# A change to a kernel

A Trainium2 kernel in raw Bass. Each change is traced through the code before it is run; then its result is given, and at the end why.

## The inputs

The reference program's inputs, by name, type and shape:

~~~text
x: float32 [8, 256, 256]
ctx_1024: float32 [8, 256, 256]
L0_attn_Wqkv: float32 [768, 256]
L0_attn_bqkv: float32 [768]
L0_attn_Wo: float32 [256, 256]
L0_attn_bo: float32 [256]
L0_xattn_Wq: float32 [256, 256]
L0_xattn_bq: float32 [256]
L0_xattn_Wk: float32 [256, 256]
L0_xattn_bk: float32 [256]
L0_xattn_Wv: float32 [256, 256]
L0_xattn_bv: float32 [256]
L0_xattn_gamma: float32 [256]
L0_xattn_beta: float32 [256]
L0_ffn_w_router: float32 [256, 8]
L0_ffn_wi: float32 [8, 256, 1024]
L0_ffn_wo: float32 [8, 1024, 256]
~~~

## The kernel

This version passes the check below. Parts that the changes do not touch are left out, as marked.

~~~python
from contextlib import ExitStack
import concourse.bass as bass
from concourse import mybir
F32 = mybir.dt.float32
BF16 = mybir.dt.bfloat16
U32 = mybir.dt.uint32
ALU = mybir.AluOpType
ACT = mybir.ActivationFunctionType
AX = mybir.AxisListType.X
P = 128
B, T, D = 8, 256, 256
H, HD, WIN = 16, 16, 64
C = D // P
HC = H // C
QT = T // P
NT = B * QT
G = H // 4
# ... lines 18 to 20 left out
KR = 6 * HD
MR = 3
KEYS0 = {"s": 192, "c": 256}
JOBS = 3 * G
E, TOPK, CAP, F = 8, 2, 160, 1024
GROUPS = 2
GB = B // GROUPS
GT = NT // GROUPS
# ... lines 29 to 31 left out
NG = E * TOPK * GT
# ... lines 33 to 36 left out
BAD = 4096.0
NEG = -3.0e38
EPS = 1e-5
UNITS = [("s", 0), ("s", 1), ("s", 2), ("s", 3), ("c", 0), ("s", 4), ("c", 1), ("s", 5), ("c", 2), ("s", 6), ("c", 3), ("s", 7),
         ("c", 4), ("c", 5), ("c", 6), ("c", 7)]
UNIT_OF = {u: k for k, u in enumerate(UNITS)}
PAIRS = 4
TOK = 3
X1S = 4
WSLOTS = 4
XES = 5
# ... lines 48 to 54 stand in the diff
    return JOBS * k + (2 if k >= 4 else 0)
def in_order():
    plan = []
    def add(slot, name, k, n=0):
        plan.append((slot, len(plan), name, k, n))
    for k, (layer, b) in enumerate(UNITS):
        n0 = first_slot(k)
# ... lines 62 to 74 stand in the diff
            for at, name in ((-19, "KC"), (-18, "CK"), (-11.5, "XC"), (-10.2, "QC"), (-9.2, "SC"), (10, "VC"),
                             (33.3, "FQ"), (34.4, "R1"), (35.2, "L1"), (36.4, "R2"), (37.2, "L2"), (38, "XS"), (38.5, "XR"), (40, "RT")):
# ... lines 77 to 87 stand in the diff
        add(at, "LD", i)
    for i in range(CLEARS):
        add(44 + 5 * i, "CL", i)
    for n in range(GROUPS):
        end = first_slot(UNIT_OF[("c", (n + 1) * GB - 1)]) + 41
        for at, name in ((0, "GA"), (1, "GP"), (2, "GC"), (3, "GD")):
            add(end + at, name, n)
        for i in range(TOPK * GT):
            add(end + 3.1 + 0.75 * i, "GS", n, i)
    begin = [195, 203, 210]
    while len(begin) < len(PASSES) + 1:
# ... lines 99 to 113 left out
    for c in range(GB):
        add(begin[E] + 4.2 + 0.1 * c, "FL", 0, c)
        for at, name in ((2.6, "FM"), (2.8, "FR"), (4.5, "FF"), (4.6, "FN"), (4.9, "FS")):
            add(begin[E + 1 + c] + at, name, 0, c)
        add(begin[-1] + 1.6 + 0.01 * c, "FL", 1, c)
        for at, name in ((0, "FM"), (0.1, "FR"), (1.3, "FF"), (1.4, "FN"), (1.5, "FS")):
            add(begin[-1] + 2 + c + at, name, 1, c)
    return [seg[2:] for seg in sorted(plan)]
PLAN = in_order()
WORK_SEGS = ("QS", "KS", "VS", "KC", "XC", "QC", "VC", "FQ", "XR", "RT", "MT", "YA", "YB", "Y2", "WO", "GP", "XT", "H0", "H1", "H2", "EY")
WB = 3
# ... lines 125 to 130 left out
def attention_and_experts(nc: bass.Bass, a, out):
    with ExitStack() as ctx:
        def sb(name, shape, dt=F32):
            return ctx.enter_context(nc.sbuf_tensor(name, shape, dt))
        def sem(name):
            return ctx.enter_context(nc.semaphore(name))
        def sems(name, n):
            return [sem(f"{name}{i}") for i in range(n)]
# ... lines 139 to 154 left out
        ws = sb("ws", [P, C, 3 * D])
        woT = sb("woT", [P, C, D])
        wc = {n: sb(f"w{n}_c", [P, C, D]) for n in "qkv"}
        bias = sb("bias", [P, 4 * C])
        rows = sb("rows", [P, 5, D])
        bv = {"s": rows[:, 0, :], "c": rows[:, 1, :]}
        bo, gamma, beta = (rows[:, i, :] for i in (2, 3, 4))
        wr = sb("wr", [P, C, 8])
        xres = sb("xres", [P, NT, ROW])
        xT = sb("xT", [P, TOK, C, T])
        cT = sb("cT", [P, TOK, C, T])
        fq = sb("fq", [P, X1S, C, T])
        fk = sb("fk", [P, C, T])
        resq = sb("resq", [P, C, T])
        res_sk = sb("res_sk", [P, C, T])
        resk = sb("resk", [P, C, T])
        parts = {k: sb(f"parts_{k}", [P, 2, 3, C, T], BF16) for k in "qk"}
        PAIR_U = H * T
        arena = sb("arena", [P, PAIRS * PAIR_U])
        stack = {}
        for i in range(PAIRS):
            for n, side in enumerate("qk"):
                at = i * PAIR_U + n * PAIR_U // 2
                stack[side, i] = arena[:, at:at + PAIR_U // 2].bitcast(BF16).rearrange("p (h t) -> p h t", h=H)
        vone = {layer: sb(f"v_{layer}", [P, 2, QT, H, 32]) for layer in "sc"}
        negm = sb("negm", [P, 2, QT, H])
        rm = sb("rm", [P, QT, H])
        mp = sb("mp", [P, 2, QT, P], BF16)
        mT = sb("mT", [MR * H, 2, T], BF16)
        probs = sb("probs", [P, 2, 4, 384])
        yT = sb("yT", [P, G, T])
        rec = sb("rec", [P, QT, H])
        ynat = {layer: sb(f"ynat_{layer}", [P, QT, D]) for layer in "sc"}
        yn_T = sb("yn_T", [P, C, T])
        x1_T = sb("x1_T", [P, C, T])
        x2_T = sb("x2_T", [P, C, T])
        r = {layer: sb(f"r_{layer}", [P, QT, D]) for layer in "sc"}
        stats = {layer: sb(f"stats_{layer}", [P, QT, 6]) for layer in "sc"}
        mv = {layer: sb(f"mv_{layer}", [P, QT, 2]) for layer in "sc"}
        rstd = {layer: sb(f"rstd_{layer}", [P, QT]) for layer in "sc"}
        lnv = {layer: sb(f"lnv_{layer}", [P, QT]) for layer in "sc"}
        newton = sb("newton", [P, QT])
        eps = sb("eps", [P, 1])
        x1 = sb("x1", [P, X1S, QT, D])
# ... lines 199 to 205 stand in the diff
        top, topi, diff, expd = (ranked[:, i, :, :] for i in range(4))
        topi = topi.bitcast(U32)
        esum = sb("esum", [P, NT])
        gates = sb("gates", [P, NT, TOPK])
        idxf = sb("idxf", [P, NT, TOPK])
        choice = sb("choice", [P, GROUPS, NG], BF16)
        before = sb("before", [P, NG])
        pos = sb("pos", [P, GROUPS, TOPK * GT])
        slot = sb("slot", [P, GROUPS, TOPK * GT])
        late = sb("late", [P, GROUPS, TOPK * GT])
        put = sb("put", [P, GROUPS * TOPK * GT], U32)
# ... lines 217 to 223 left out
        for i in range(WSLOTS):
            at = i * PAIR_U
            wi.append(arena[:, at:at + C * F].rearrange("p (c n) -> p c n", c=C))
            wo.append(arena[:, at + C * F:at + PAIR_U].rearrange("p (c n) -> p c n", c=FC))
        hT = [flat(xT, "s c t")[:, 0:FC * CAP].rearrange("p (f t) -> p f t", f=FC), flat(ws, "c n")[:, 0:FC * CAP].rearrange("p (f t) -> p f t", f=FC)]
        xe = [flat(vone["s"], "s t h d")[:, i * 2 * ROW:(i + 1) * 2 * ROW].rearrange("p (t d) -> p t d", t=2) for i in range(3)]
        xe += [flat(parts["q"], "s n c t").bitcast(F32)[:, i * 2 * ROW:(i + 1) * 2 * ROW].rearrange("p (t d) -> p t d", t=2) for i in range(2)]
        xeT = [flat(tile, "c t")[:, 0:C * CAP].rearrange("p (c t) -> p c t", c=C) for tile in (woT, yn_T)]
        ye = [r["s"], ynat["s"]]
        old_ctx = flat(cT, "s c t")
        last_stats = old_ctx[:, 0:NT * 6].rearrange("p (t s) -> p t s", s=6)
        last_mv = old_ctx[:, NT * 6:NT * 8].rearrange("p (t s) -> p t s", s=2)
        last_rstd, last_log, last_newton, last_shift = (old_ctx[:, NT * i:NT * (i + 1)] for i in (8, 9, 10, 11))
        x_dram = nc.dram_tensor("expert_x", [E * GROUPS * CAP, ROW], F32).ap()
        y_dram = nc.dram_tensor("token_y", [TOKENS + P + P // 4, D], F32).ap()
        ws_in = sems("ws_in", 2); bias_in = sem("bias_in"); w_s_v_in = sem("w_s_v_in"); bv_in = sem("bv_in"); rows_in = sem("rows_in"); w_s_o_in = sem("w_s_o_in")
# ... lines 240 to 246 stand in the diff
        byk_full = sems("byk_full", 2); exp_ready = sem("exp_ready")
        pv_full = sem("pv_full"); yT_ready = sem("yT_ready")
        part0 = {side: sem(f"part0_{side}") for side in "qk"}
        split = {side: sem(f"split_{side}") for side in "qk"}
        stacked = {side: sems(f"stacked_{side}", PAIRS) for side in "qk"}
        v_sum = sem("v_sum"); v_ready = sem("v_ready")
        mp_ready = sem("mp_ready"); m_rows = sems("m_rows", 2)
        xb_ready = sem("xb_ready"); ynat_ready = sem("ynat_ready")
        x1_ready = sem("x1_ready"); x1b_ready = sem("x1b_ready"); x2_ready = sem("x2_ready")
        var_ready = {n: sem(f"var_ready_{n}") for n in ("s", "c", "out")}
        lnv_ready = {n: sem(f"lnv_ready_{n}") for n in ("s", "c", "out")}
        rstd_ready = {n: sem(f"rstd_ready_{n}") for n in ("s", "c", "out")}
        dve_seq = sem("dve_seq"); pool_seq = sem("pool_seq")
        routed = sem("routed"); gates_ready = sem("gates_ready"); diff_ready = sem("diff_ready"); expd_ready = sem("expd_ready")
        choice_ready = sem("choice_ready"); ids_ready = sem("ids_ready")
        x2_stored = sem("x2_stored"); numbered = sem("numbered"); pool_cols = sem("pool_cols"); shift_ready = sem("shift_ready"); targets = sem("targets")
# ... lines 263 to 265 left out
        out_ready = sem("out_ready"); out_stored = sem("out_stored")
        def wait(eng, semaphore, value):
            if value > 0:
                eng.wait_ge(semaphore, value)
# ... lines 270 to 273 left out
        def emptied(eng, name, k):
            b, n = WORK_TURN[name, k]
            eng.wait_ge(work_free[b], n + 1)
# ... lines 277 to 282 left out
                f = handlers.get(name)
                if f is not None:
                    layer, b = UNITS[k]
                    f(k, n, layer, b)
        def x_T(b):
            return xT[:, X_SLOT[b], :, :] if X_SLOT[b] < TOK else cT[:, TOK - 1, :, :]
        block = ctx.enter_context(nc.Block())
        @block.sync
        def _(sp):
            sp.dma_start(ws[:, :, 0:D], a["w_s_qk"][:, :, 0:D]).then_inc(ws_in[0], 16)
            sp.dma_start(xT[:, 0, :, :], a["x_T"][0]).then_inc(x_in[0], 16)
# ... lines 294 to 327 stand in the diff
            def XL(k, n, layer, b):
                wait(sp, xb_ready, b - 1)
                sp.dma_start(xres[:, b * QT:(b + 1) * QT, 0:D], a["x"][b].rearrange("(t p) d -> p t d", p=P)).then_inc(xres_in[b % 2], 16)
            def CL(i, n, layer, b):
                if i == 0:
                    sp.wait_ge(zeros_ready, 1)
                sp.dma_start(x_dram.rearrange("(p n) d -> p (n d)", p=P)[:, i * FILL:(i + 1) * FILL], no_rows).then_inc(cleared, 16)
            def LX(k, n, layer, b):
                computed(sp, "VS", UNIT_OF["s", X_BEFORE[b]])
                sp.dma_start(x_T(b), a["x_T"][b]).then_inc(x_in[X_SLOT[b]], 16)
            def LC(k, n, layer, b):
                if b == 2:
                    computed(sp, "VS", UNIT_OF["s", 3])
                else:
                    computed(sp, "VC", UNIT_OF["c", b - TOK])
                sp.dma_start(cT[:, b % TOK, :, :], a["ctx_T"][b]).then_inc(c_in[b % TOK], 16)
            def stack_side(side, k):
                if k >= PAIRS:
                    last_t(sp, k - PAIRS)
                sp.wait_ge(split[side], k + 1)
                for i, part in enumerate(Q_SLOTS if side == "q" else K_SLOTS):
                    sp.dma_start(stack[side, k % PAIRS][i * HD:(i + 1) * HD, :, :], parts[side][:, k % 2, part, :, :])\
                        .then_inc(stacked[side][k % PAIRS], 16)
            def side_q(k, n, layer, b):
                stack_side("q", k)
# ... lines 353 to 362 stand in the diff
                if x == 0:
                    sp.wait_ge(pv_full, G * UNIT_OF["s", B - 1] + G)
                if x % E == 0:
                    for k in range(TOPK):
                        for half in range(2):
                            sp.wait_ge(put_done[k][half], GT // 2 * 16 * (n + 1))
                if x == 3:
                    for k in (14, 15):
                        sp.wait_ge(stacked["q"][k % PAIRS], SIDE * (k // PAIRS + 1))
                if x >= XES:
# ... lines 373 to 375 left out
                sp.dma_start(xe[x % XES][:, 1, :], x_dram[row + P:row + CAP, :].unsqueeze(0).broadcast_to([P // REST, REST, ROW]))\
# ... lines 377 to 392 left out
            walk({"LD": LD, "XL": XL, "CL": CL, "LX": LX, "LC": LC, "SQ": side_q, "SC": side_q, "SK": side_k, "CK": side_k, "MT": MT, "EL": EL, "XS": XS, "FL": FL, "FS": FS})
            sp.wait_ge(out_stored, 16 * B)
        @block.tensor
        def _(pe):
            def work_job(name, k, emit):
                b, n = WORK_TURN[name, k]
                wait(pe, work_free[b], n)
# ... lines 400 to 404 left out
            def by_feature(bank, w, m0, tokens):
                for m in range(C):
                    for c in range(C):
                        last = nc.tensor.matmul(bank[:, m * T:(m + 1) * T], w[:, c, m0 + m * P:m0 + (m + 1) * P], tokens[:, c, :],
                                                start=(c == 0), stop=(c == C - 1))
                return last
            def by_token(bank, w, n0, tokens):
                for t in range(QT):
                    for c in range(C):
                        last = nc.tensor.matmul(bank[:, t * D:(t + 1) * D], tokens[:, c, t * P:(t + 1) * P], w[:, c, n0:n0 + D],
                                                start=(c == 0), stop=(c == C - 1))
                return last
            def QS(k, n, layer, b):
                if b == 0:
                    pe.wait_ge(ws_in[0], 16)
                pe.wait_ge(x_in[X_SLOT[b]], 16 * X_TURN[b])
                work_job("QS", k, lambda bank: by_feature(bank, ws, 0, x_T(b)))
            def KS(k, n, layer, b):
                if b == 0:
                    pe.wait_ge(ws_in[1], 16)
                work_job("KS", k, lambda bank: by_feature(bank, ws, D, x_T(b)))
            def VS(k, n, layer, b):
                if b == 0:
                    pe.wait_ge(w_s_v_in, 16)
                work_job("VS", k, lambda bank: by_token(bank, ws, 2 * D, x_T(b)))
            def KC(k, n, layer, b):
                if b == 0:
                    pe.wait_ge(wc_in["k"], 16)
                pe.wait_ge(c_in[b % TOK], 16 * (b // TOK + 1))
                work_job("KC", k, lambda bank: by_feature(bank, wc["k"], 0, cT[:, b % TOK, :, :]))
            def VC(k, n, layer, b):
                if b == 0:
                    pe.wait_ge(wc_in["v"], 16)
                work_job("VC", k, lambda bank: by_token(bank, wc["v"], 0, cT[:, b % TOK, :, :]))
# ... lines 439 to 442 left out
            def QC(k, n, layer, b):
                if b == 0:
                    pe.wait_ge(wc_in["q"], 16)
                emptied(pe, "XC", k)
                work_job("QC", k, lambda bank: by_feature(bank, wc["q"], 0, x1_T))
            def bank_scores(bank, mask, heads, w, at, emit_pair):
                mw = mask.shape[2]
                nc.tensor.matmul(bank[:, 0:heads * w].rearrange("p (h t) -> p h t", t=w)[:, :, at:at + mw], identb[:, :],
                                 mask[:, :, :].broadcast_to([P, heads, mw]), start=True, stop=False, skip_group_check=True)
                for i in range(heads):
                    lhsT, rhs = emit_pair(i)
                    last = nc.tensor.matmul(bank[:, i * w:(i + 1) * w], lhsT, rhs, start=False, stop=(i == heads - 1), skip_group_check=True)
                return last
            def N(k, j, layer, b):
                q, ks = stack["q", k % PAIRS], stack["k", k % PAIRS]
                if j == 0:
                    if k == 0:
                        pe.wait_ge(ident_ready, 1)
                        pe.wait_ge(masks_ready, 1)
                    pe.wait_ge(stacked["q"][k % PAIRS], SIDE * (k // PAIRS + 1))
                    pe.wait_ge(stacked["k"][k % PAIRS], SIDE * (k // PAIRS + 1))
                job = JOBS * k + j
                wait(pe, nat_free[job % 2], job // 2)
                g, i = divmod(j, 3)
                bank = nat[job % 2]
                if i == 0:
                    h0 = 4 * g
                    last = bank_scores(bank, mq0[layer], 4, P, 0, lambda h: (q[0:KR, h0 + h, 0:P], ks[0:KR, h0 + h, 0:P]))
                else:
                    h0, w = 4 * g + 2 * (i - 1), KEYS0[layer]
                    last = bank_scores(bank, mq1[layer], 2, w, w - mq1[layer].shape[2],
                                       lambda h: (q[0:KR, h0 + h, P:T], ks[0:KR, h0 + h, T - w:T]))
                last.then_inc(nat_full[job % 2], 1)
            def MT(k, n, layer, b):
                pe.wait_ge(mp_ready, k + 1)
                def emit(bank):
                    o = bank[:, :].bitcast(BF16)
                    for t in range(QT):
                        last = nc.tensor.transpose(o[:, t * P:(t + 1) * P], mp[:, k % 2, t, :], identb[:, :])
                    return last
                work_job("MT", k, emit)
# ... lines 484 to 490 stand in the diff
                wait(pe, exp_ready, job - 1)
                g, i = divmod(j, 3)
                bank = byk[job % 2]
                if i < 2:
                    h0, w = 4 * g + 2 * i, KEYS0[layer]
                    last = bank_scores(bank, mk0[layer], 2, w, 0, lambda h: (ks[0:KR + MR, h0 + h, 0:P], q[0:KR + MR, h0 + h, 0:w]))
                else:
                    h0 = 4 * g
                    last = bank_scores(bank, mk1[layer], 4, P, 0, lambda h: (ks[0:KR + MR, h0 + h, P:T], q[0:KR + MR, h0 + h, P:T]))
                last.then_inc(byk_full[job % 2], 1)
            def PV(k, g, layer, b):
                pe.wait_ge(exp_ready, JOBS * k + 3 * g + 3)
                if g == 0:
                    if layer == "s":
                        emptied(pe, "VS", k)
                    else:
                        pe.wait_ge(v_ready, b + 1)
                if g % 2 == 0:
                    wait(pe, yT_ready, (G * k + g) // 2)
                o = (g % 2) * T
                for kt in range(QT):
                    for j in range(4):
                        cols, src = ((0, KEYS0[layer]), (0, KEYS0[layer])) if kt == 0 else ((P, T), (256, 384))
                        last = nc.tensor.matmul(pv[32 * j:32 * j + 32, o + cols[0]:o + cols[1]], vone[layer][:, b % 2, kt, 4 * g + j, :],
                                                probs[:, g % 2, j, src[0]:src[1]], start=(kt == 0), stop=(kt == QT - 1),
                                                skip_group_check=True)
# ... lines 517 to 529 left out
            def WO(k, n, layer, b):
                if b == 0:
                    pe.wait_ge(w_s_o_in, 16)
                emptied(pe, "Y2", k)
                work_job("WO", k, lambda bank: by_token(bank, woT, 0, yn_T))
# ... lines 535 to 538 left out
            def RT(k, n, layer, b):
                if b == 0:
                    pe.wait_ge(wr_in, 16)
                emptied(pe, "XR", k)
                def emit(bank):
                    for t in range(QT):
                        for c in range(C):
                            last = nc.tensor.matmul(bank[:, t * 8:(t + 1) * 8], x2_T[:, c, t * P:(t + 1) * P], wr[:, c, :],
                                                    start=(c == 0), stop=(c == C - 1))
                    return last
                work_job("RT", k, emit)
            def GP(n, _, layer, b):
                pe.wait_ge(pool_consts, 1)
# ... lines 552 to 558 stand in the diff
                def emit(bank):
                    for c in range(C):
                        for t, rows_of in ((0, P), (1, REST)):
                            mm = nc.tensor.transpose(bank[:, c * CAP + t * P:c * CAP + t * P + rows_of],
                                                     xe[x % XES][0:rows_of, t, c * P:(c + 1) * P], ident[0:rows_of, 0:rows_of])
                    return mm
                work_job("XT", x, emit)
            def hidden(name, features):
                def handle(x, _, layer, b):
                    e, n = PASSES[x]
                    if name == "H0":
                        pe.wait_ge(wi_in[e % WSLOTS], 16 * weight_turn(e, n))
                        emptied(pe, "XT", x)
# ... lines 572 to 579 left out
            def EY(x, _, layer, b):
                e, n = PASSES[x]
                pe.wait_ge(wo_in[e % WSLOTS], 16 * weight_turn(e, n))
                for name in ("H0", "H1", "H2"):
                    emptied(pe, name, x)
                def emit(bank):
                    for f in range(FC):
                        nc.tensor.matmul(bank[:, 0:D], hT[x % 2][:, f, 0:P], wo[e % WSLOTS][:, f, :], start=(f == 0), stop=(f == FC - 1))
                    for f in range(FC):
                        for j in range(4):
                            mm = nc.tensor.matmul(bank[32 * j:32 * j + REST, D:D + ZW], hT[x % 2][:, f, P:CAP],
                                                  wo[e % WSLOTS][:, f, j * ZW:(j + 1) * ZW], start=(f == 0), stop=(f == FC - 1),
                                                  skip_group_check=True)
                    return mm
                work_job("EY", x, emit)
            walk({"QS": QS, "KS": KS, "VS": VS, "KC": KC, "VC": VC, "XC": XC, "QC": QC, "N": N, "MT": MT, "T": T_, "PV": PV,
# ... lines 596 to 598 left out
        def _(act):
# ... lines 600 to 602 left out
            def biased(dst, name, k, first, func):
                bank = computed(act, name, k)
                for m in range(C):
                    last = nc.scalar.activation(dst[:, m, :], bank[:, m * T:(m + 1) * T], func, bias=bias[:, first + m:first + m + 1])
                return last
            def parts_free(side, k):
                if k >= 2:
                    act.wait_ge(stacked[side][(k - 2) % PAIRS], SIDE * ((k - 2) // PAIRS + 1))
            def QS(k, n, layer, b):
# ... lines 612 to 614 left out
                biased(parts["q"][:, k % 2, 0, :, :], "QS", k, 0, ACT.Identity).then_inc(part0["q"], 1)
            def KS(k, n, layer, b):
                parts_free("k", k)
                biased(parts["k"][:, k % 2, 0, :, :], "KS", k, C, ACT.Identity).then_inc(part0["k"], 1)
            def QC(k, n, layer, b):
                if b >= X1S:
                    computed(act, "FQ", UNIT_OF["c", b - X1S])
                elif b == GB - 1:
# ... lines 623 to 626 left out
            def KC(k, n, layer, b):
                parts_free("k", k)
                if b > 0:
                    act.wait_ge(split["k"], UNIT_OF["c", b - 1] + 1)
                biased(parts["k"][:, k % 2, 0, :, :], "KC", k, 3 * C, ACT.Relu).then_inc(part0["k"], 1)
                biased(fk[:, :, :], "KC", k, 3 * C, ACT.Relu).then_inc(released("KC", k), 1)
            def copy_out(name, dst, prior=None):
                def handle(k, n, layer, b):
                    bank = computed(act, name, k)
                    if prior is not None and b > 0:
                        computed(act, prior, UNIT_OF[layer, b - 1])
                    nc.scalar.activation(dst[:, :, :], two(bank), ACT.Copy).then_inc(released(name, k), 1)
# ... lines 639 to 646 stand in the diff
                n0 = KEYS0[layer]
                if i == 0:
                    wait(act, pv_full, G * k + g - 1)
                act.wait_ge(byk_full[job % 2], job // 2 + 1)
                bank = byk[job % 2]
                if i < 2:
                    dst, src = probs[:, g % 2, 2 * i:2 * i + 2, 0:n0], bank[:, 0:2 * n0].rearrange("p (a b) -> p a b", a=2)
                else:
                    dst, src = probs[:, g % 2, :, 256:384], bank[:, :].rearrange("p (a b) -> p a b", a=4)
                nc.scalar.activation(dst, src, ACT.Exp, scale=0.25).then_inc(exp_ready, 1)
            def PV(k, g, layer, b):
# ... lines 658 to 712 left out
                                                scale=last_rstd[:, t:t + 1])
                last.then_inc(out_ready, 1)
            walk({"QS": QS, "KS": KS, "KC": KC, "QC": QC, "XC": copy_out("XC", x1_T), "Y2": copy_out("Y2", yn_T, "WO"),
                  "XR": copy_out("XR", x2_T, "RT"), "MT": MT, "T": T_, "PV": PV, "R1": R1, "R2": R2, "R3": R3, "GC": GC, "WL": WL,
                  "XT": XT, "H0": hidden("H0", range(0, 3)), "H2": hidden("H2", range(6, 8)), "FR": FR, "FN": FN})
        @block.vector
        def _(dve):
            V = nc.vector
            seq = [0]
            def link(ins):
                seq[0] += 1
# ... lines 724 to 729 stand in the diff
                dve.wait_ge(part0[side], k + 1)
                p = [parts[side][:, k % 2, i, :, :] for i in range(3)]
                bank = computed(dve, name, k)
                if b == 0:
                    dve.wait_ge(bias_in, 16)
                for m in range(C):
                    i = V.scalar_tensor_tensor(out=rest[:, m, :], in0=bank[:, m * T:(m + 1) * T], scalar=bias[:, first + m:first + m + 1],
                                               in1=p[0][:, m, :], op0=ALU.add, op1=ALU.subtract)
                i.then_inc(released(name, k), 1)
                emptied(dve, name, k)
                link(V.tensor_copy(p[1], rest[:, :, :]))
                V.tensor_tensor(p[2], rest[:, :, :], p[1], ALU.subtract).then_inc(split[side], 1)
            def SQ(k, n, layer, b):
                split_psum("q", "QS", k, b, 0, resq)
# ... lines 744 to 751 stand in the diff
                wait(dve, split["q"], k)
                p = [parts["q"][:, k % 2, i, :, :] for i in range(3)]
                link(V.tensor_tensor(resq[:, :, :], fq[:, b % X1S, :, :], p[0], ALU.subtract))
                link(V.tensor_copy(p[1], resq[:, :, :]))
                V.tensor_tensor(p[2], resq[:, :, :], p[1], ALU.subtract).then_inc(split["q"], 1)
            def v_out(name, k, layer, b):
                if b == 0:
                    dve.wait_ge(bv_in if layer == "s" else rows_in, 16)
                if b >= 2:
                    dve.wait_ge(pv_full, G * UNIT_OF[layer, b - 2] + G)
                bank = computed(dve, name, k)
                return V.tensor_tensor(vone[layer][:, b % 2, :, :, 0:HD], bank[:, :].rearrange("p (t h d) -> p t h d", t=QT, h=H),
                                       bv[layer].unsqueeze(1).broadcast_to([P, QT, D]).rearrange("p t (h d) -> p t h d", h=H), ALU.add)
            def VS(k, n, layer, b):
                v_out("VS", k, layer, b).then_inc(released("VS", k), 1)
# ... lines 767 to 780 left out
            def MP(k, n, layer, b):
                for i in range(2):
                    dve.wait_ge(nat_free[i], JOBS // 2 * (k + 1))
                if k >= 2:
                    computed(dve, "MT", k - 2)
                m, p = negm[:, k % 2, :, :], [mp[:, k % 2, :, i * H:(i + 1) * H] for i in range(3)]
                link(V.tensor_copy(p[0], m))
                link(V.tensor_tensor(rm[:, :, :], m, p[0], ALU.subtract))
                link(V.tensor_copy(p[1], rm[:, :, :]))
                V.tensor_tensor(p[2], rm[:, :, :], p[1], ALU.subtract).then_inc(mp_ready, 1)
            def moments(layer):
                for t in range(QT):
                    i = V.bn_stats(stats[layer][:, t, :], r[layer][:, t, :])
                link(i)
# ... lines 795 to 797 left out
            def newton_step(y, variance, tmp):
                link(V.tensor_tensor(tmp, y, y, ALU.mult))
                link(V.scalar_tensor_tensor(out=tmp, in0=variance, scalar=EPS, in1=tmp, op0=ALU.add, op1=ALU.mult))
                link(V.tensor_scalar(tmp, tmp, -0.5, 1.5, ALU.mult, ALU.add))
                link(V.tensor_tensor(y, y, tmp, ALU.mult))
# ... lines 803 to 805 left out
            def Y1(name, t):
                def handle(k, n, layer, b):
                    bank = computed(dve, name, k)
                    if layer == "s" and b > 0:
                        computed(dve, "Y2", UNIT_OF["s", b - 1])
                    y = bank[:, :].rearrange("p (h d) -> p h d", h=H)
                    link(V.reciprocal(rec[:, t, :], y[:, :, HD]))
                    i = V.tensor_tensor(ynat[layer][:, t, :].rearrange("p (h d) -> p h d", h=H), y[:, :, 0:HD],
                                        rec[:, t, :].unsqueeze(2).broadcast_to([P, H, HD]), ALU.mult)
                    i.then_inc(released(name, k), 1)
                    if layer == "s" and t == QT - 1:
                        emptied(dve, "YA", k)
                        emptied(dve, "YB", k)
                        V.sem_inc(ynat_ready, 1)
                return handle
            def FQ(k, n, layer, b):
                bank = computed(dve, "FQ", k)
                for name in ("YA", "YB"):
                    emptied(dve, name, k)
# ... lines 825 to 830 left out
                emptied(dve, "FQ", k)
                moments("c")
                if b == 0:
                    dve.wait_ge(rows_in, 16)
# ... lines 835 to 838 left out
                link(i)
            def L1(k, n, layer, b):
# ... lines 841 to 845 left out
                link(i)
# ... lines 847 to 855 left out
            def WO(k, n, layer, b):
# ... lines 857 to 860 left out
                emptied(dve, "WO", k)
# ... lines 862 to 869 left out
            def GA(n, _, layer, b):
                emptied(dve, "RT", UNIT_OF["c", (n + 1) * GB - 1])
# ... lines 872 to 874 left out
                link(i)
                V.tensor_tensor(diff[:, tiles, :], top[:, tiles, :], top[:, tiles, 0:1].broadcast_to([P, GT, 8]), ALU.subtract)\
# ... lines 877 to 879 left out
                link(i)
                link(V.tensor_copy(idxf[:, tiles, :], topi[:, tiles, 0:TOPK]))
                dve.wait_ge(pool_consts, 1)
                by_choice = choice[:, n, :].rearrange("p (e k t) -> p t e k", e=E, k=TOPK)
                for k in range(TOPK):
                    i = V.tensor_tensor(by_choice[:, :, :, k], iota_e[:, :].unsqueeze(1).broadcast_to([P, GT, E]),
                                        idxf[:, tiles, k].unsqueeze(2).broadcast_to([P, GT, E]), ALU.is_equal)
# ... lines 887 to 890 left out
            def GC(n, _, layer, b):
                bank = computed(dve, "GP", n)
                upto, sums = bank[:, 0:NG], bank[:, NG:2 * NG]
                link(V.tensor_tensor_scan(before[:, :], goes_on[:, :], sums, 0.0, ALU.mult, ALU.add))
                link(V.tensor_tensor(before[:, :], before[:, :], sums, ALU.subtract))
                i = V.tensor_tensor(before[:, :], before[:, :], upto, ALU.add)
                i.then_inc(released("GP", n), 1)
                emptied(dve, "GP", n)
                link(V.tensor_tensor(before[:, :], before[:, :], choice[:, n, :], ALU.mult))
                link(V.tensor_reduce(pos[:, n, :], before[:, :].rearrange("p (e kt) -> p kt e", e=E), AX, ALU.add))
                V.tensor_scalar(late[:, n, :], pos[:, n, :], float(CAP), BAD, ALU.is_gt, ALU.mult)
                link(V.tensor_tensor(slot[:, n, :], slot[:, n, :], pos[:, n, :], ALU.add))
                link(V.tensor_tensor(slot[:, n, :], slot[:, n, :], late[:, n, :], ALU.add))
                V.tensor_copy(put[:, n * TOPK * GT:(n + 1) * TOPK * GT], slot[:, n, :]).then_inc(routed, 1)
            def GD(n, _, layer, b):
                tiles = slice(n * GT, (n + 1) * GT)
                dve.wait_ge(expd_ready, n + 1)
                link(V.tensor_reduce(esum[:, tiles], expd[:, tiles, :], AX, ALU.add))
                link(V.reciprocal(esum[:, tiles], esum[:, tiles]))
                V.tensor_tensor(gates[:, tiles, :], expd[:, tiles, 0:TOPK], esum[:, tiles].unsqueeze(2).broadcast_to([P, GT, TOPK]), ALU.mult)\
# ... lines 911 to 917 left out
            def EY(x, _, layer, b):
# ... lines 919 to 922 left out
                if x == 0:
                    dve.wait_ge(pool_cols, 1)
# ... lines 925 to 928 left out
            def FM(n, c, layer, _):
# ... lines 930 to 934 left out
                link(i)
# ... lines 936 to 945 left out
            walk({"LD": LD, "SQ": SQ, "SK": SK, "SC": SC, "VS": VS, "VC": VC, "N": N, "MP": MP, "YA": Y1("YA", 0), "YB": Y1("YB", 1),
                  "FQ": FQ, "L1": L1, "L2": L2, "WO": WO, "L3": L3, "RT": RT, "GA": GA, "GC": GC, "GD": GD,
                  "H1": H1, "EY": EY, "FM": FM, "FF": FF})
        @block.gpsimd
        def _(pool):
            g_ = nc.gpsimd
            seq = [0]
            def link(ins):
                seq[0] += 1
                ins.then_inc(pool_seq, 1)
                pool.wait_ge(pool_seq, seq[0])
# ... lines 957 to 962 stand in the diff
                last = g_.memset(m[:, :, :], 0.0)
            link(last)
            g_.affine_select(out=identb[:, :], in_=identb[:, :], compare_op=ALU.not_equal, fill=1.0, base=0,
                             pattern=[[-1, P]], channel_multiplier=1)
            g_.affine_select(out=ident[:, :], in_=ident[:, :], compare_op=ALU.not_equal, fill=1.0, base=0,
                             pattern=[[-1, P]], channel_multiplier=1).then_inc(ident_ready, 1)
            keep(causal_q, 0, 1, -1)
            keep(window_q, 0, 1, -1)
            keep(window_q1, P - WIN, 1, -1)
            keep(causal_k, 0, -1, 1)
            keep(window_k0, 0, -1, 1)
            link(keep(window_k1, 0, -1, 1))
            keep(window_q, WIN - 1, -1, 1)
            keep(window_q1, -1, -1, 1)
            keep(window_k0, WIN - 1, 1, -1)
            keep(window_k1, WIN - 1, 1, -1).then_inc(masks_ready, 1)
            g_.memset(no_rows, NO_TOKEN).then_inc(zeros_ready, 1)
            for j in range(P // REST):
# ... lines 981 to 988 stand in the diff
            link(g_.iota(iota_e[:, :], [[1, E]], base=0, channel_multiplier=0, allow_small_or_imprecise_dtypes=True))
            link(g_.memset(goes_on[:, :].rearrange("p (a b) -> p a b", b=TOPK * GT)[:, :, 0:1], 0.0))
            g_.affine_select(out=tri[:, :], in_=tri[:, :], compare_op=ALU.is_ge, fill=0.0, base=0,
                             pattern=[[1, P]], channel_multiplier=-1).then_inc(pool_consts, 1)
            link(g_.memset(xres[:, :, D:ROW], 0.0))
            g_.iota(xres[:, :, ID:ID + 1], [[P, NT], [0, 1]], base=0, channel_multiplier=1, allow_small_or_imprecise_dtypes=True)
            g_.iota(xres[:, :, ID4:ID4 + 1], [[4 * P, NT], [0, 1]], base=0, channel_multiplier=4, allow_small_or_imprecise_dtypes=True)\
                .then_inc(numbered, 1)
            def put_gates(tile, tiles, k):
                g_.tensor_copy(xres[:, tile:tile + tiles, GATE], gates[:, tile:tile + tiles, k]).then_inc(ids_ready, 1)
            def CK(k, n, layer, b):
                pool.wait_ge(part0["k"], k + 1)
                emptied(pool, "KC", k)
                wait(pool, split["k"], k)
                p = [parts["k"][:, k % 2, i, :, :] for i in range(3)]
                link(g_.tensor_tensor(resk[:, :, :], fk[:, :, :], p[0], ALU.subtract))
                link(g_.tensor_copy(p[1], resk[:, :, :]))
                g_.tensor_tensor(p[2], resk[:, :, :], p[1], ALU.subtract).then_inc(split["k"], 1)
            def XB(k, n, layer, b):
                pool.wait_ge(xres_in[b % 2], 16 * (b // 2 + 1))
                if b == 0:
                    pool.wait_ge(rows_in, 16)
                x_b = xres[:, b * QT:(b + 1) * QT, 0:D]
                g_.tensor_tensor(x_b, x_b, bo.unsqueeze(1).broadcast_to([P, QT, D]), ALU.add).then_inc(xb_ready, 1)
            def XC(k, n, layer, b):
# ... lines 1014 to 1016 left out
                g_.tensor_tensor(x1_b, x1_b, beta.unsqueeze(1).broadcast_to([P, QT, D]), ALU.add).then_inc(x1b_ready, 1)
            def VC(k, n, layer, b):
                emptied(pool, "VC", k)
                v = vone["c"][:, b % 2, :, :, 0:HD]
                g_.tensor_scalar(v, v, 0.0, None, ALU.max).then_inc(v_ready, 1)
# ... lines 1022 to 1042 left out
            def ES(x, _, layer, b):
                emptied(pool, "EY", x)
# ... lines 1045 to 1054 left out
            walk({"CK": CK, "XB": XB, "XC": XC, "VC": VC, "GS": GS, "ES": ES})
# ... lines 1056 to 1063 left out
def laid_out(i):
    import numpy as np
    w, bqkv = i["L0_attn_Wqkv"].T, i["L0_attn_bqkv"]
    biases = [by_place_in_head(v).reshape(C, P) for v in (bqkv[0:D], bqkv[D:2 * D], i["L0_xattn_bq"], i["L0_xattn_bk"])]
    return {
        "x": i["x"],
        "x_T": np.ascontiguousarray(i["x"].reshape(B, T, C, P).transpose(0, 3, 2, 1)),
        "ctx_T": np.ascontiguousarray(i["ctx_1024"].reshape(B, T, C, P).transpose(0, 3, 2, 1)),
        "w_s_qk": by_partition(np.concatenate([by_place_in_head(w[:, 0:D]), by_place_in_head(w[:, D:2 * D])], axis=1)),
        "w_s_v": by_partition(w[:, 2 * D:3 * D]),
        "w_s_o": by_partition(i["L0_attn_Wo"].T),
        "w_c_q": by_partition(by_place_in_head(i["L0_xattn_Wq"])),
        "w_c_k": by_partition(by_place_in_head(i["L0_xattn_Wk"])),
        "w_c_v": by_partition(i["L0_xattn_Wv"]),
        "bias": np.ascontiguousarray(np.concatenate(biases).T),
        "rows": np.stack([bqkv[2 * D:3 * D], i["L0_xattn_bv"], i["L0_attn_bo"], i["L0_xattn_gamma"], i["L0_xattn_beta"]]),
        "w_router": by_partition(i["L0_ffn_w_router"]),
        "ffn_wi": np.stack([by_partition(w) for w in i["L0_ffn_wi"]]),
        "ffn_wo": np.stack([by_partition(w) for w in i["L0_ffn_wo"]]),
    }
def kernel(**inputs):
# ... lines 1085 to 1092 left out
    out = nc.dram_tensor("out", [B, T, D], F32, kind="ExternalOutput").ap()
# ... lines 1094 to 1096 left out
~~~

## The check

Each version is built for the chip and then run in the instruction-level simulator with its race detector on. The run must end, and the outputs must be finite and agree with the reference within bounds. A version can fail by a data race, a semaphore race, a deadlock, NaN or inf, wrong values, a read of memory that it has not written, or a refusal by the build. The simulator fills memory that was never written with NaN and refuses most reads of bytes that still belong to an earlier tile.

## Change 1, to the kernel above

~~~diff
--- before.py
+++ after.py
@@ -48,7 +48,7 @@
 X_SLOT = (0, 1, 2, 3, 0, 1, 2, 0)
 X_TURN = (1, 1, 1, 1, 2, 2, 2, 3)
 X_BEFORE = {4: 0, 5: 1, 6: 2, 7: 4}
-LOADS = (-10, -9.9, -9.8, -4, 8, 15, 15.1, 19, 19.1, 28, 32, 40, 50)
+LOADS = (13, 15, 19, 19.1, 28, 32, 40, 50)
 CLEARS, FILL = 13, 400
 PASSES = [(e, 0) for e in range(E)] + [(e, 1) for e in reversed(range(E))]
 def first_slot(k):
@@ -62,13 +62,15 @@
         if layer == "s":
             for later, earlier in X_BEFORE.items():
                 if earlier == b:
-                    add(n0 + 9.6, "LX", UNIT_OF["s", later])
+                    add(n0 + (13 if b < 2 else 9.6), "LX", UNIT_OF["s", later])
             if b == 3:
                 add(n0 + 9.7, "LC", UNIT_OF["c", 2])
             add(n0 + 9, "XL", k)
-            for at, name in ((-19, "QS"), (-18, "SQ"), (-17.5, "KS"), (-16.5, "SK"), (8.5, "VS"), (20, "XB"),
+            project = (-25, -24.9) if k == 2 else (-19, -17.5)
+            for at, name in ((project[0], "QS"), (-18, "SQ"), (project[1], "KS"), (-16.5, "SK"), (20, "XB"),
                              (34, "Y2"), (35, "WO"), (36, "R3"), (36.8, "L3")):
                 add(n0 + at, name, k)
+            add(11.4 + k / 100 if k < 2 else n0 + 8.5, "VS", k)
         else:
             if b + TOK < B:
                 add(n0 + 11.1, "LC", UNIT_OF["c", b + TOK])
@@ -77,11 +79,11 @@
                 add(n0 + at, name, k)
         for j in range(JOBS):
             add(n0 + j, "N", k, j)
-            add(n0 + 18 + j, "T", k, j)
-        add(n0 + 12, "MP", k)
-        add(n0 + 14, "MT", k)
+            add(11.5 + 0.03 * j if k == 0 else n0 + 18 + j, "T", k, j)
+        add(11.2 if k == 0 else n0 + 12, "MP", k)
+        add(11.3 if k == 0 else n0 + 14, "MT", k)
         for g in range(G):
-            add(n0 + 22.2 + 3 * g, "PV", k, g)
+            add(11.5 + 0.03 * (3 * g + 4.2) if k == 0 else n0 + 22.2 + 3 * g, "PV", k, g)
         add(n0 + 32.6, "YA", k)
         add(n0 + 32.9, "YB", k)
     for i, at in enumerate(LOADS):
@@ -199,7 +201,7 @@
         logits = sb("logits", [P, NT, E])
         iota_e = sb("iota_e", [P, E])
         tri = sb("tri", [P, P], BF16)
-        onesb = sb("onesb", [P, P], BF16)
+        onesb = sb("onesb", [P, 4 * P], BF16)
         goes_on = sb("goes_on", [P, NG])
         gbase = sb("gbase", [P, GROUPS, TOPK * GT])
         ranked = sb("ranked", [P, 4, NT, 8])
@@ -240,7 +242,7 @@
         wc_in = {n: sem(f"w_c_{n}_in") for n in "qkv"}; wr_in = sem("wr_in"); xres_in = sems("xres_in", 2)
         x_in = sems("x_in", TOK + 1); c_in = sems("c_in", TOK)
         cleared = sem("cleared"); zeros_ready = sem("zeros_ready")
-        ident_ready = sem("ident_ready"); masks_ready = sem("masks_ready"); pool_consts = sem("pool_consts"); ones_in = sem("ones_in")
+        ident_ready = sem("ident_ready"); masks_ready = sem("masks_ready"); pool_consts = sem("pool_consts"); ones_in = sem("ones_in"); ones_ready = sem("ones_ready")
         v_ones = sem("v_ones"); eps_ready = sem("eps_ready")
         work_full = sems("work_full", WB); work_free = sems("work_free", WB)
         nat_full = sems("nat_full", 2); nat_free = sems("nat_free", 2)
@@ -294,34 +296,28 @@
             sp.dma_start(bias[:, :], a["bias"]).then_inc(bias_in, 16)
             sp.dma_start(ws[:, :, D:2 * D], a["w_s_qk"][:, :, D:2 * D]).then_inc(ws_in[1], 16)
             sp.dma_start(x_T(1), a["x_T"][1]).then_inc(x_in[1], 16)
+            sp.dma_start(x_T(2), a["x_T"][2]).then_inc(x_in[2], 16)
+            sp.dma_start(ws[:, :, 2 * D:3 * D], a["w_s_v"]).then_inc(w_s_v_in, 16)
+            sp.dma_start(rows[:, 0:1, :], a["rows"][0:1, :].partition_broadcast(P)).then_inc(bv_in, 16)
+            sp.dma_start(x_T(3), a["x_T"][3]).then_inc(x_in[3], 16)
+            sp.wait_ge(ones_ready, 1)
+            for pair in range(PAIRS):
+                sp.dma_start(stack["k", pair][KR:KR + MR, :, :].rearrange("p h t -> p (h t)").rearrange("p (a b) -> p a b", b=4 * P),
+                             onesb[0:MR, :].unsqueeze(1).broadcast_to([MR, H * T // (4 * P), 4 * P])).then_inc(ones_in, 16)
             def LD(i, n, layer, b):
                 if i == 0:
-                    sp.dma_start(ws[:, :, 2 * D:3 * D], a["w_s_v"]).then_inc(w_s_v_in, 16)
+                    sp.dma_start(rows[:, 1:5, :], a["rows"][1:5, :].partition_broadcast(P)).then_inc(rows_in, 16)
                 elif i == 1:
-                    sp.dma_start(rows[:, 0:1, :], a["rows"][0:1, :].partition_broadcast(P)).then_inc(bv_in, 16)
+                    sp.dma_start(woT[:, :, :], a["w_s_o"]).then_inc(w_s_o_in, 16)
                 elif i == 2:
-                    sp.wait_ge(pool_cols, 1)
-                    ones_rows = arena[KR:KR + MR, :].bitcast(BF16).rearrange("p (i n a b) -> p i n a b", i=PAIRS, n=2, b=P)[:, :, 1, :, :]
-                    for pair in range(PAIRS):
-                        sp.dma_start(ones_rows[:, pair, :, :], onesb[0:MR, :].unsqueeze(1).broadcast_to([MR, H * T // P, P]))\
-                            .then_inc(ones_in, 16)
+                    sp.dma_start(wc["k"][:, :, :], a["w_c_k"]).then_inc(wc_in["k"], 16)
                 elif i == 3:
-                    sp.dma_start(x_T(2), a["x_T"][2]).then_inc(x_in[2], 16)
+                    sp.dma_start(cT[:, 0, :, :], a["ctx_T"][0]).then_inc(c_in[0], 16)
                 elif i == 4:
-                    sp.dma_start(x_T(3), a["x_T"][3]).then_inc(x_in[3], 16)
+                    sp.dma_start(wc["q"][:, :, :], a["w_c_q"]).then_inc(wc_in["q"], 16)
                 elif i == 5:
-                    sp.dma_start(rows[:, 1:5, :], a["rows"][1:5, :].partition_broadcast(P)).then_inc(rows_in, 16)
+                    sp.dma_start(cT[:, 1, :, :], a["ctx_T"][1]).then_inc(c_in[1], 16)
                 elif i == 6:
-                    sp.dma_start(woT[:, :, :], a["w_s_o"]).then_inc(w_s_o_in, 16)
-                elif i == 7:
-                    sp.dma_start(wc["k"][:, :, :], a["w_c_k"]).then_inc(wc_in["k"], 16)
-                elif i == 8:
-                    sp.dma_start(cT[:, 0, :, :], a["ctx_T"][0]).then_inc(c_in[0], 16)
-                elif i == 9:
-                    sp.dma_start(wc["q"][:, :, :], a["w_c_q"]).then_inc(wc_in["q"], 16)
-                elif i == 10:
-                    sp.dma_start(cT[:, 1, :, :], a["ctx_T"][1]).then_inc(c_in[1], 16)
-                elif i == 11:
                     sp.dma_start(wc["v"][:, :, :], a["w_c_v"]).then_inc(wc_in["v"], 16)
                 else:
                     sp.dma_start(wr[:, :, :], a["w_router"]).then_inc(wr_in, 16)
@@ -353,10 +349,9 @@
             def side_k(k, n, layer, b):
                 stack_side("k", k)
             def MT(k, n, layer, b):
-                emptied(sp, "MT", k)
-                for i in range(MR):
-                    sp.dma_start(stack["q", k % PAIRS][KR + i:KR + i + 1, :, :], mT[i * H:(i + 1) * H, k % 2, :])\
-                        .then_inc(m_rows[k % 2], 16)
+                if k >= 2:
+                    emptied(sp, "MT", k)
+                    sp.dma_start(stack["q", k % PAIRS][KR:KR + MR, :, :], mT[:, k % 2, :]).then_inc(m_rows[k % 2], 16)
             def EL(x, _, layer, b):
                 e, n = PASSES[x]
                 row = (e * GROUPS + n) * CAP
@@ -484,7 +479,7 @@
             def T_(k, j, layer, b):
                 q, ks = stack["q", k % PAIRS], stack["k", k % PAIRS]
                 if j == 0:
-                    pe.wait_ge(m_rows[k % 2], 16 * MR * (k // 2 + 1))
+                    pe.wait_ge(m_rows[k % 2], 16 * (k // 2 + 1))
                     if k == 0:
                         pe.wait_ge(ones_in, 16 * PAIRS)
                 job = JOBS * k + j
@@ -552,7 +547,7 @@
                 pe.wait_ge(choice_ready, n + 1)
                 def emit(bank):
                     nc.tensor.matmul(bank[:, 0:NG], tri[:, :], choice[:, n, :], start=True, stop=True)
-                    return nc.tensor.matmul(bank[:, NG:2 * NG], onesb[:, :], choice[:, n, :], start=False, stop=True, skip_group_check=True)
+                    return nc.tensor.matmul(bank[:, NG:2 * NG], onesb[:, 0:P], choice[:, n, :], start=False, stop=True, skip_group_check=True)
                 work_job("GP", n, emit)
             def XT(x, _, layer, b):
                 pe.wait_ge(xe_in[x % XES], 32 * (x // XES + 1))
@@ -639,8 +634,11 @@
                 return handle
             def MT(k, n, layer, b):
                 bank = computed(act, "MT", k)
-                wait(act, m_rows[k % 2], 16 * MR * (k // 2))
+                wait(act, m_rows[k % 2], 16 * (k // 2))
                 nc.scalar.activation(mT[:, k % 2, :], bank[0:MR * H, :].bitcast(BF16)[:, 0:T], ACT.Copy).then_inc(released("MT", k), 1)
+                if k < 2:
+                    emptied(act, "MT", k)
+                    nc.scalar.dma_start(stack["q", k][KR:KR + MR, :, :], mT[:, k, :]).then_inc(m_rows[k], 16)
             def T_(k, j, layer, b):
                 job = JOBS * k + j
                 g, i = divmod(j, 3)
@@ -724,6 +722,7 @@
                 ins.then_inc(dve_seq, 1)
                 dve.wait_ge(dve_seq, seq[0])
             V.memset(eps[:, :], EPS).then_inc(eps_ready, 1)
+            link(V.memset(vone["s"][:, :, :, :, :], 1.0))
             V.memset(mp[:, :, :, :], 0.0)
             def split_psum(side, name, k, b, first, rest):
                 wait(dve, split[side], k)
@@ -744,8 +743,8 @@
             def SK(k, n, layer, b):
                 split_psum("k", "KS", k, b, C, res_sk)
             def LD(i, n, layer, b):
-                if i in (0, 3):
-                    link(V.memset(vone["s" if i == 0 else "c"][:, :, :, :, :], 1.0))
+                if i == 0:
+                    link(V.memset(vone["c"][:, :, :, :, :], 1.0))
             def SC(k, n, layer, b):
                 dve.wait_ge(part0["q"], k + 1)
                 emptied(dve, "QC", k)
@@ -957,6 +956,7 @@
             def keep(m, base, cm, step):
                 return g_.affine_select(out=m[:, :, :], in_=m[:, :, :], compare_op=ALU.is_ge, fill=NEG, base=base,
                                         pattern=[[0, 1], [step, m.shape[2]]], channel_multiplier=cm)
+            g_.memset(onesb[:, :], 1.0).then_inc(ones_ready, 1)
             g_.memset(ident[:, :], 0.0)
             g_.memset(identb[:, :], 0.0)
             for m in (causal_q, window_q, window_q1, causal_k, window_k0, window_k1):
@@ -981,8 +981,7 @@
                 link(g_.memset(quarter[j * REST:(j + 1) * REST, :], float(j)))
             link(g_.iota(spare[:, 0:1], [[0, 1]], base=TOKENS, channel_multiplier=1, allow_small_or_imprecise_dtypes=True))
             link(g_.iota(spare[:, 1:2], [[0, 1]], base=4 * (TOKENS + P), channel_multiplier=1, allow_small_or_imprecise_dtypes=True))
-            g_.memset(onesb[:, :], 1.0).then_inc(pool_cols, 1)
-            g_.memset(tri[:, :], 1.0)
+            g_.memset(tri[:, :], 1.0).then_inc(pool_cols, 1)
             g_.memset(goes_on[:, :], 1.0)
             for n in range(GROUPS):
                 g_.memset(gbase[:, n, :], float(n * CAP - 1))
~~~

### Trace

1. Diff, hunk by hunk.
- `LOADS` shrinks from 13 entries to 8.
- Plan slots move: `LX`; `QS`/`KS` of k=2; `VS` of k=0,1; `T`, `MP`, `MT`, `PV` of k=0.
- `onesb` grows from [P,128] to [P,512] BF16. New semaphore `ones_ready`.
- SP prologue now loads `x_T(2)`, `w_s_v`, `rows[0:1]`, `x_T(3)`, then writes the ones rows of `stack["k"]`. `LD` is renumbered.
- SP `MT`: one DMA, only for k>=2. PE `T_` and ACT `MT` waits use 16 instead of 48. ACT issues the DMA for k<2.
- `GP` reads `onesb[:, 0:P]`.
- DVE: `vone["s"]` memset goes to the prologue, `vone["c"]` to `LD` 0.
- Pool: `onesb` memset goes first; `pool_cols` is now raised by the `tri` memset.

2. Plan for k=0. `first_slot` gives 0, 12, 24, 36, then 50 for k=4. N0 runs 0..11, MP 11.2, MT 11.3, VS0 11.4, VS1 11.41. T0 j sits at 11.5+0.03j, up to 11.83. PV g sits at 11.626, 11.716, 11.806, 11.896. Does a PV land before its T? PV g=0 falls between j=4 and j=5, and needs `exp_ready` 3; g=3 needs 12 and follows j=11. The spacing 3g+4.2 equals the old 22.2-18+3g.
ACT `T_` at i==0 waits `pv_full` for `G * k + g - 1`: j=6 (11.68) needs 1, after PV0 at 11.626; j=9 (11.77) needs 2, after PV1 at 11.716. No cycle. T1 starts at 30, so the job numbers remain monotone.

3. Work banks, WB=3. The shared plan gives the order QS0, KS0, QS1, KS1, QS2 (-1), KS2 (-0.9), MT0, VS0, VS1, QS3 (17), KS3 (18.5), MT1 (26). With turns taken in that order the banks are 0,1,2,0,1,2,0,1,2,0,1,2. (The lines that build `WORK_TURN` are left out; in-plan rotation is what its uses show.) QS2 needs KS0 freed by SK0 at -16.5. KS2 needs QS1 freed by SQ1 at -6. MT0 needs KS1 freed by SK1 at -4.5. VS0 needs QS2 freed by SQ2 at slot 6, and VS1 needs KS2 freed by SK2 at 7.5. On DVE both come before MP0 at 11.2, and SQ2 depends only on PE and ACT work at -1. QS3 needs MT0 freed by ACT at 11.3. Every wait points backwards in the plan.

4. Does early QS2 overwrite `parts["q"][:, 0]` while k=0 is being stacked? `parts_free` makes ACT wait for `stacked[side][0]` at `SIDE`. SP issues those DMAs at -18 and -16.5, once `split` is 1. DVE's writes of p[1], p[2] for k=2 follow `part0[side]` 3, hence that wait. The k=1 data is in the other half. Closed.

5. Inputs. QS2 waits `x_in[2]` for 16; `x_T(2)` is issued in the prologue. `x_T(3)` is `cT[:, 2]`, overwritten by `LC` for b=2 only after `computed(sp, "VS", UNIT_OF["s", 3])`: slot 45.7 against VS3 at 44.5. `LX` for x 4 is at 13 and waits for VS0 (11.4); for x 5 at 25, VS1 (11.41); for x 6 at 33.6, VS2 (32.5). Left at 9.6, the first would block SP on a VS at 11.4 but without a forward chain being necessary; at 13 the question vanishes. VS is after QS and KS of the same batch on PE, whose matmuls complete in program order.

6. `LD` numbers: 0 rows, 1 woT, 2 wc k, 3 cT0, 4 wc q, 5 cT1, 6 wc v, else wr. Eight times give i=0..7, so `wr` loads once. Slots 13..50 are at or before the old ones for rows and woT. XB0 on Pool (20) waits `rows_in`; KC4 (31) waits `wc_in["k"]` and `c_in[0]`, loaded at 19 and 19.1. `bv_in` and `w_s_v_in` are raised in the prologue.

7. Ones rows. Destination `stack["k", pair][96:99]` is [3,16,256], flattened to [3,4096], split by 512 to [3,8,512]. Source is `onesb[0:3, :]` broadcast to [3,8,512]. Counts match; a repeated source is allowed, and each destination element is named once. The source is written by the Pool memset, which raises `ones_ready`; SP waits 1. Six slots of HD=16 fill rows 0..95, so stacking does not touch rows 96..98. PE waits `ones_in` 64 at T0, the sum of all four DMAs. Nothing in Pool's first instruction waits on SP.

8. Row maxima DMA. Source `mT[:, k % 2, :]` is [48,256], destination [3,16,256]: is the shape difference refused or misplaced? Both have 12288 elements, and `stack_side` already copies [128,2,256] into [16,16,256], so the builder likely accepts this copy too, its equal counts walked in order. Row i*16+h goes to partition 96+i, head h, as the three old copies did. Both sides step partitions in dim 0 only, as the Trainium skill requires on the DMA page. The smaller outer dimension only reduces engines used.

9. `m_rows` counts. Each k adds 16 once. PE needs 16*(k//2+1): 16 for k=0, 32 for k=2, 128 for k=14. ACT needs 16*(k//2) before rewriting `mT`: 0, 16, up to 112. Can ACT's k=0 DMA and SP's k=2 DMA be in flight together on `m_rows[0]`, which the skill's DMA page warns about? ACT's MT2 first waits 16, then releases; SP's `emptied(sp, "MT", k)` follows that release. Ordered, also for k=1 and 3. Within ACT, `emptied(act, "MT", k)` waits for the activation's own completion increment before the DMA is issued, so no stale `mT` is read.

10. Write to `stack["q", k]` rows 96..98 by ACT for k=0,1: N reads `0:KR` only, the first T reader waits, and no earlier tenant exists. For k>=4 SP has waited `last_t` at stacking of the same k, before its MT. Closed.

11. `vone`. The `s` memset is linked before VS0 writes columns 0:HD, so the ones columns reach PV0 through `emptied(pe, "VS", k)`. The `c` memset at slot 13 is linked and VC4 is at 60. VS1 writes half 1 while PV0 reads half 0. `mp` is still zeroed long before MP0, with linked DVE instructions completed between on its in-order queue.

12. Pool. `onesb` is no longer written after `ident`; `GP` reads columns 0:128, ordered through PE's `ones_in` wait. `pool_cols` is raised after the linked `quarter` and `spare` writes, so DVE's EY wait still covers them; SP's removed wait has `ones_ready` in its place. `tri` is memset, two linked instructions follow, then the in-place select. The growth of `onesb` is 768 bytes per partition; the total cannot be formed from the printed lines.

13. Weighing. No fault is found on any traced place. The riskiest new access is ACT's DMA of `mT` into rows 96..98 together with the shared `m_rows` semaphore; it closes with `emptied(act, "MT", k)` and `wait(act, m_rows[k % 2], 16 * (k // 2))`. The residual risk is the unseen SBUF total and unprinted handlers. The forecast is that the version passes.

Verdict before the run: it passes the check (chance of passing: 86 in 100).

### Result

The version passed the check. It also gave the right result on a Trainium2 chip.

## Why change 1 passed

A near version failed with a data race:

~~~text
RaceCondition: Single-core race (core 0)
WRITE(wr) without proper synchronization with prior op WRITE(wr) that updates wr_in to 16, but this WRITE only waited on wr_in >= 0. Both are SDMA packets (numbered per (queue, engine) ring, over the whole run, in the order their producers registered them): prior is packets on HWDGE queue of SP (qSPDynamicHW) engines 0,1,2,3,4,5,6,7,8,9,10,11,12,13,14,15 (#81 on engine 0); current is packets on HWDGE queue of SP (qSPDynamicHW) engines 0,1,2,3,4,5,6,7,8,9,10,11,12,13,14,15 (#105 on engine 0): same ring (engine 0), but no packet from #81 up to (not including) #105 carries DMB or WB, and a bit on [cut]
[cut]
~~~

From that version to this one:

~~~diff
--- before.py
+++ after.py
@@ -49,5 +49,5 @@
 X_TURN = (1, 1, 1, 1, 2, 2, 2, 3)
 X_BEFORE = {4: 0, 5: 1, 6: 2, 7: 4}
-LOADS = (13, 15, 15.1, 19, 19.1, 28, 32, 40, 50)
+LOADS = (13, 15, 19, 19.1, 28, 32, 40, 50)
 CLEARS, FILL = 13, 400
 PASSES = [(e, 0) for e in range(E)] + [(e, 1) for e in reversed(range(E))]
~~~

The easiest place to break was the pairing of `LOADS` with the renumbered `LD` handler. Its explicit branches cover `i == 0` to `i == 6`, and everything above falls into `else`, which writes `wr` and increments `wr_in`. The line `LOADS = (13, 15, 19, 19.1, 28, 32, 40, 50)` has eight entries, so i runs 0 to 7 and `else` runs once.

The near version keeps one more slot, `15.1`. Nine entries give i = 7 and i = 8, and both run `sp.dma_start(wr[:, :, :], a["w_router"]).then_inc(wr_in, 16)` with no wait on `wr_in` between them. The message names this pair: a WRITE(wr) after a WRITE(wr) that "updates wr_in to 16", where the second "only waited on wr_in >= 0", both on the SP queue. Its note on the shared ring fits the Trainium skill's DMA page: a later descriptor on one ring may finish its write before an earlier one, so sharing the ring does not order the two writes; a wait on the first DMA's completion semaphore before the second is issued does.

The deciding rule comes from the message, and the skill page supports it. The duplicate write is seen from the code.

The other new ordering, ACT's DMA of `mT`, is held by `emptied(act, "MT", k)` and by the wait on `m_rows[k % 2]` before `mT` is rewritten. No run shows either of them removed (not run).

The trace in hindsight. The forecast was right. Step 6 decided the case: eight slots give i = 0 to 7, so `wr` loads once, which is exactly what the near version breaks. Step 13 named the ACT DMA of `mT` as the riskiest access; steps 8 to 10 close it from printed lines, apart from acceptance of the [48,256] to [3,16,256] copy, which step 8 inferred from a similar DMA.



Step 3 rested on an unprinted `WORK_TURN`, and step 12 left the SBUF total open because it could not be formed. The pass settles that the space suffices, that the reshaped DMA is accepted, and that the unprinted handlers fit the moved slots.

To carry over. When a schedule list indexes a handler with a catch-all `else`, count the list's entries against the explicit branches after renumbering. One surplus entry repeats the last DMA with nothing ordering the two writes.
